# A change to a kernel

A Trainium2 kernel in raw Bass. Each change is traced through the code before it is run; then its result is given, and at the end why.

## The inputs

From the reference program:

~~~python
kernel_name = 'mk_gps_d1_gnn_r8_894e48'
~~~

The reference program's inputs, by name, type and shape:

~~~text
x: float32 [12500, 256]
src: int32 [212500]
dst: int32 [212500]
L0_gnn_W_gcn: float32 [256, 256]
L0_gnn_b_gcn: float32 [256]
L0_gnn_W_V: float32 [256, 256]
L0_mix_w_qkv: float32 [1536, 256]
L0_mix_w_out: float32 [256, 512]
L0_mix_b_out: float32 [256]
L0_ffn_sW1: float32 [256, 256]
L0_ffn_sb1: float32 [256]
L0_ffn_sW2: float32 [256, 128]
L0_ffn_sb2: float32 [128]
L0_ffn_sW3: float32 [128, 256]
L0_ffn_sb3: float32 [256]
L0_ffn_eW1: float32 [4, 256, 128]
L0_ffn_eb1: float32 [4, 128]
L0_ffn_eW2: float32 [4, 128, 64]
L0_ffn_eb2: float32 [4, 64]
L0_ffn_eW3: float32 [4, 64, 256]
L0_ffn_eb3: float32 [4, 256]
L0_ffn_gW: float32 [256, 4]
L0_ffn_gb: float32 [4]
~~~

## The kernel

This version passes the check below. Parts that the changes do not touch are left out, as marked.

~~~python
import math
from contextlib import ExitStack
import concourse.bass as bass
import numpy as np
from concourse import mybir
from concourse.bass import ds
F32, BF16, I32 = mybir.dt.float32, mybir.dt.bfloat16, mybir.dt.int32
ALU = mybir.AluOpType
ACT = mybir.ActivationFunctionType
AX = mybir.AxisListType.X
N, E = 12500, 212500
P = 128
NT = -(-N // P)
NPAD = NT * P
LAST = N - (NT - 1) * P
D = 256
K = 7
GE = K * P
NG = E // GE
TAILT = -(-(E - NG * GE) // P)
ET = NG * K + TAILT
W = 64
ZN = NPAD + W
HEADS, DH = 8, 64
INNER = HEADS * DH
NP = NT // 2
CH = 7
NCH = NT // CH
GP1 = NT
GPP = 3
NPL = (NG - GP1) // GPP
EPS_LN = 1e-5
EPS_NRM = 1e-12
BETA = 0.1
R9 = 3 * 3 * 5
LB = 8
WH = -(-W // LB) + 1
DA = -(-NPAD // (LB * P))
BG = 3
NB = NG // BG
NCA = 12
T_ACT = 3
NWEIGHTS = 18
def wait(e, sem, value):
    if isinstance(value, int) and value <= 0:
        return
    e.wait_ge(sem, value)
def build(nc, x, src_t, dst_t, dst_rows, w_kvT, w_q, w_oT, w_V, w_gcn, b_gcn, b_out, sW1, eW1, sW2, eW2,
          sW3, eW3, gW, gb, h_bias, o_bias, c_ident, c_iota, c_rank, c_limit, c_pick, c_parts, c_low, c_trash, out):
    table = nc.dram_tensor("table", (NPAD, 3 * D), BF16, kind="Internal").ap()
    zsum = nc.dram_tensor("zsum", (NPAD + P, D), F32, kind="Internal").ap()
    ctx = ExitStack()
    with ctx:
        def sb(name, shape, dt=F32):
            return ctx.enter_context(nc.sbuf_tensor(name, shape, dt))
        def sem(name):
            return ctx.enter_context(nc.semaphore(name))
        zT = sb("zT", [P, 2, ZN])
        G = sb("G", [P, 2 * K, 3 * D], BF16)
# ... lines 60 to 162 left out
        pb = [ctx.enter_context(nc.psum_tensor(f"bank{i}", [P, 512], F32)) for i in range(8)]
        AGG = [pb[s][:, 0:2 * W].rearrange("p (c w) -> p c w", c=2) for s in range(2)]
        S = {n: sem("s_" + n) for n in (
# ... lines 166 to 170 left out
            "rs stand_v stand_p stand_s xf0 xf1 xf2 xf3 xfpad tf ttr ttf ag p12 vv ssq rr y st nb u tru ut gates lg eg gap ed w5 wt wtc "
            "h1 h1e wb h2 h2e h2w pout oo st0 st1 "
            "g_idx g_gat g_e g_ch g_sum g_copy g_sc g_zero g_clear g_ztr g_zld g_zcp g_oh g_ab g_dps").split()}
        def stand(e):
            e.sem_inc(S[{"Pool": "stand_p", "SP": "stand_s"}.get(e.engine.name, "stand_v")], 1)
        def first_columns(of, engine, most):
            return nc.values_load_multi_w_load_instructions(
                of, [engine], min_val=0, max_val=most,
                skip_runtime_bounds_check_because="destinations are nodes, and the table ends past them")[1]
        def sp_group_idx(sp, g, it, s, k=K):
            wait(sp, S[f"gat{s}"], it * (16 * K))
            stand(sp)
            sp.dma_start(idx[:, s, 0:k], src_t[:, ds(g * K, k)]).then_inc(S[f"idx{s}"], 16)
# ... lines 184 to 191 left out
        def dve_onehot(dve, g, s, k=K):
            wait(dve, S["agg"], g - 1)
            nc.vector.tensor_tensor(oh[:, s, 0:k, :],
                                    dloc[:, ds(g * K, k)].unsqueeze(2).to_broadcast([P, k, W]),
                                    iota_w[:, :].unsqueeze(1).to_broadcast([P, k, W]),
                                    ALU.is_equal).then_inc(S["oh"], 1)
        def pe_group(pe, g, it, s, k=K):
            pe.wait_ge(S[f"gat{s}"], it * (16 * K) + 16 * k)
            pe.wait_ge(S["oh"], g + 1)
            wait(pe, S["acc"], g - 1)
            for j in range(k):
                for part in range(3):
                    for c in range(2):
                        o_ = part * D + c * P
                        last = nc.tensor.matmul(AGG[s][:, c, :], G[:, s * K + j, o_:o_ + P], oh[:, s, j, :],
                                                start=(j == 0 and part == 0 and c == 0),
                                                stop=(j == k - 1 and part == 2 and c == 1),
                                                skip_group_check=True)
            last.then_inc(S["agg"], 1)
        def dve_group_add(dve, g, s):
            dve.wait_ge(S["agg"], g + 1)
            wait(dve, S["acc"], g)
            b, = first_columns(base_i[0:1, ds(g, 1)], mybir.EngineType.DVE, NPAD)
            win = zT[:, :, ds(b, W)]
            nc.vector.tensor_tensor(win, win, AGG[s], ALU.add).then_inc(S["acc"], 1)
        def dve_polish(dve, v, guess, tmp, to, sem_, at_):
            V = nc.vector
# ... lines 219 to 224 left out
        KPS = (2, 7)
        def sp_kv_x(sp, i, s, last=False):
            wait(sp, S["td"], 2 * i - 2)
            stand(sp)
            if last:
                sp.wait_ge(S["xkpad"], 1)
            rows = LAST if last else P
            sp.dma_start(xk[0:rows, s, :], x[ds(i * P, rows), :]).then_inc(S[f"xk{s}"], 16)
        def act_kv_scale(act, i, it, s):
            act.wait_ge(S[f"xk{s}"], it * 16 + 16)
            wait(act, S["hth"], i - 1)
            nc.scalar.activation(tk[:, s, :], xk[:, s, :], ACT.Identity, scale=c_[:, ds(i, 1)],
                                 bias=cb[:, ds(i, 1)]).then_inc(S["td"], 1)
            nc.scalar.activation(dk[:, s, :], xk[:, s, :], ACT.Identity, scale=cD[:, ds(i, 1)],
                                 bias=cbD[:, ds(i, 1)]).then_inc(S["td"], 1)
        def pe_kv_transpose(pe, i, s):
            pe.wait_ge(S["td"], 2 * i + 2)
            wait(pe, S["tt"], i)
            for c in range(2):
                last = nc.tensor.transpose(pb[6][:, c * P:c * P + P],
                                           tk[:, s, c * P:c * P + P], ident[:, :])
            last.then_inc(S["tr"], 1)
        def act_kv_transposed(act, i, s):
            act.wait_ge(S["tr"], i + 1)
            wait(act, S["v_ps"], i - 1)
            nc.scalar.activation(ttk[:, s, :, :], pb[6][:, 0:256].rearrange(
                "p (c n) -> p c n", c=2), ACT.Copy).then_inc(S["tt"], 1)
# ... lines 252 to 272 left out
        def act_kv_norm(act, i):
            act.wait_ge(S["chain_kv"], 7 * i + 3)
            nc.scalar.activation(kn, pr, ACT.Ln).then_inc(S["kn"], 1)
            act.wait_ge(S["kn"], 2 * i + 1)
            nc.scalar.activation(kr, kn, ACT.Exp, scale=-0.5).then_inc(S["kn"], 1)
# ... lines 278 to 302 left out
        def pe_hth(pe, i, s):
            nc.tensor.matmul(pb[5][:, 0:256], tk[:, s, 0:P], dk[:, s, :], start=False, stop=False,
                             skip_group_check=True)
            nc.tensor.matmul(pb[5][:, 256:384], tk[:, s, P:D], dk[:, s, P:D], start=False, stop=False,
                             skip_group_check=True).then_inc(S["hth"], 1)
        def sp_mid(sp):
            sp.dma_start(wv_m, w_V.rearrange("(c p) n -> p c n", p=P)).then_inc(S["mid_w"], 16)
            sp.dma_start(wq_m, w_q.rearrange("(h p) n -> p h n", p=P)).then_inc(S["mid_w"], 16)
            sp.dma_start(wo_m, w_oT.rearrange("(h p) n -> p h n", p=P)).then_inc(S["mid_w"], 16)
# ... lines 312 to 368 left out
        def act_a_scale(act, j, it, s):
            wait(act, S["ttr"], 2 * j)
            for t in range(2):
                act.wait_ge(S[f"xf{2 * s + t}"], it * 16 + 16)
                nc.scalar.activation(tf[:, t, :], xf[:, 2 * s + t, :], ACT.Identity,
                                     scale=c_[:, ds(2 * j + t, 1)],
                                     bias=cb[:, ds(2 * j + t, 1)]).then_inc(S["tf"], 1)
        def pe_a_transpose(pe, j):
            for t in range(2):
                pe.wait_ge(S["tf"], 2 * j + t + 1)
                wait(pe, S["vv"], 4 * j)
                for c in range(2):
                    last = nc.tensor.transpose(pb[2][:, t * 256 + c * P:t * 256 + c * P + P],
                                               tf[:, t, c * P:c * P + P], ident[:, :])
                last.then_inc(S["ttr"], 1)
        def act_a_transposed(act, j):
            wait(act, S["p12"], 2 * j)
            for t in range(2):
                act.wait_ge(S["ttr"], 2 * j + 2)
                nc.scalar.activation(ttf[:, t, :], pb[2][:, t * 256:t * 256 + 256],
                                     ACT.Copy).then_inc(S["ttf"], 1)
# ... lines 390 to 398 left out
        def pe_a(pe, j, t):
# ... lines 400 to 408 left out
            last.then_inc(S["p12"], 1)
        def dve_a_v(dve, j):
            for t in range(2):
                n = 2 * j + t
                dve.wait_ge(S["p12"], 2 * j + 2)
                wait(dve, S["rr"], 2 * j)
                nc.vector.scalar_tensor_tensor(vv[:, t, :], bB[:, :], dsq[:, ds(n, 1)], pb[2][:, t * D:t * D + D],
                                               ALU.mult, ALU.add).then_inc(S["vv"], 1)
                dve.wait_ge(S["vv"], 2 * n + 1)
                nc.vector.scalar_tensor_tensor(vv[:, t, :], pb[3 + t][:, 0:D], deg[:, ds(n, 1)], vv[:, t, :],
                                               ALU.mult, ALU.add).then_inc(S["vv"], 1)
# ... lines 420 to 429 left out
        NCOLS = 24
        NST = 12
# ... lines 432 to 461 left out
        def dve_a_y3(dve, j):
            dve.wait_ge(S["rs"], 4 * j + 4)
            wait(dve, S["u"], 2 * j)
            dve_polish(dve, vr, rs1, nt_, rstd, S["st"], NST * j + 9)
            nc.vector.scalar_tensor_tensor(nb_, mvf[:, :, 0], -1.0, rstd, ALU.mult, ALU.mult).then_inc(S["nb"], 1)
        def act_a_norm1(act, j):
            act.wait_ge(S["st"], NST * j + 1)
            nc.scalar.activation(rs0, lo, ACT.Ln, scale=2.0 ** 20).then_inc(S["rs"], 1)
            act.wait_ge(S["rs"], 4 * j + 1)
            nc.scalar.activation(rs0, rs0, ACT.Exp, scale=-0.5, bias=lnb[:, :]).then_inc(S["rs"], 1)
        def act_a_norm2(act, j):
            act.wait_ge(S["st"], NST * j + 9)
            nc.scalar.activation(rs1, vr, ACT.Ln).then_inc(S["rs"], 1)
            act.wait_ge(S["rs"], 4 * j + 3)
            nc.scalar.activation(rs1, rs1, ACT.Exp, scale=-0.5).then_inc(S["rs"], 1)
        def act_a_u(act, j, s):
            wait(act, S["tru"], j)
            act.wait_ge(S["nb"], j + 1)
            for t in range(2):
                nc.scalar.activation(uu[:, t, :], yy[:, s, t, :], ACT.Identity, scale=rstd[:, t:t + 1],
                                     bias=nb_[:, t:t + 1]).then_inc(S["u"], 1)
        def pe_b_transpose(pe, j):
            pe.wait_ge(S["u"], 2 * j + 2)
            wait(pe, S["h2w"], 2 * j)
            for t in range(2):
                for c in range(2):
                    last = nc.tensor.transpose(pb[5][:, c * 256 + t * P:c * 256 + t * P + P],
                                               uu[:, t, c * P:c * P + P], ident[:, :])
            last.then_inc(S["tru"], 1)
        def act_b_transposed(act, j):
            act.wait_ge(S["tru"], j + 1)
            wait(act, S["h1"], 6 * j)
            nc.scalar.activation(uT, pb[5][:, :].rearrange("p (c n) -> p c n", c=2),
                                 ACT.Copy).then_inc(S["ut"], 1)
        H1PS = [pb[b][:, h * 256:h * 256 + 256] for b in (6, 7, 6) for h in range(2)]
        H2PS = [pb[7][:, 0:256], pb[7][:, 256:512], pb[6][:, 0:256]]
        WBPS = [pb[5][:, 0:256], pb[5][:, 256:512]]
        OPS = [pb[7][:, 0:256], pb[7][:, 256:512]]
        GPS = pb[5][:, 0:8].rearrange("p (t e) -> p t e", t=2)
        WTPS = pb[5][0:R9, 0:256]
        def pe_b_gates(pe, j):
            pe.wait_ge(S["ut"], j + 1)
            for t in range(2):
                for c in range(2):
                    last = nc.tensor.matmul(GPS[:, t, :], uT[:, c, t * P:t * P + P], gw[:, c, :],
                                            start=(c == 0), stop=(c == 1))
            last.then_inc(S["gates"], 1)
        def pe_b_first(pe, j, ms):
            for m in ms:
                if m == 0:
                    wait(pe, S["oo"], 2 * j)
                if m == 4:
                    pe.wait_ge(S["h1e"], 6 * j + 2)
                for c in range(2):
                    last = nc.tensor.matmul(H1PS[m], w1[:, c, m, :], uT[:, c, :],
                                            start=(c == 0), stop=(c == 1))
                last.then_inc(S["h1"], 1)
        def act_b_first(act, j, ms):
            for m in ms:
                act.wait_ge(S["h1"], 6 * j + m // 2 * 2 + 2)
                if m == 0:
                    wait(act, S["h2"], 3 * j)
                nc.scalar.activation(h1[:, m, :], H1PS[m], ACT.Relu, bias=hb[:, m:m + 1]).then_inc(S["h1e"], 1)
        NGATE = 21
        def dve_b_gate1(dve, j):
            ga = S["gap"]
            dve.wait_ge(S["gates"], j + 1)
            nc.vector.tensor_tensor(lg, GPS, gbB[:, :].rearrange("p (t e) -> p t e", t=2),
                                    ALU.add).then_inc(ga, 1)
            dve.wait_ge(ga, NGATE * j + 1)
            nc.vector.tensor_reduce(v2[0], lg, AX, ALU.max).then_inc(ga, 1)
            dve.wait_ge(ga, NGATE * j + 2)
            nc.vector.tensor_tensor(lg, lg, v2[0].unsqueeze(2).to_broadcast([P, 2, 4]),
                                    ALU.subtract).then_inc(ga, 1)
        def act_b_gate1(act, j):
            act.wait_ge(S["gap"], NGATE * j + 3)
            nc.scalar.activation(e_g, lg, ACT.Exp).then_inc(S["eg"], 1)
        def dve_b_gate2(dve, j):
            ga = S["gap"]
            n = [3]
            def chain(ins):
                ins.then_inc(ga, 1)
                n[0] += 1
                dve.wait_ge(ga, NGATE * j + n[0])
            V = nc.vector
            rk = rank[:, :].rearrange("p (t e) -> p t e", t=2)
            def bc(v):
                return v.unsqueeze(2).to_broadcast([P, 2, 4])
            dve.wait_ge(S["eg"], j + 1)
            chain(V.tensor_reduce(v2[1], e_g, AX, ALU.add))
            chain(V.reciprocal(v2[2], v2[1]))
            chain(V.tensor_tensor(gt, e_g, bc(v2[2]), ALU.mult))
            chain(V.tensor_reduce(v2[3], gt, AX, ALU.max))
            chain(V.tensor_tensor(t8, gt, bc(v2[3]), ALU.is_equal))
            chain(V.tensor_tensor(t8, t8, rk, ALU.mult))
            chain(V.tensor_reduce(v2[4], t8, AX, ALU.max))
            chain(V.tensor_tensor(o1, rk, bc(v2[4]), ALU.is_equal))
            chain(V.scalar_tensor_tensor(g2, o1, -4.0, gt, ALU.mult, ALU.add))
            chain(V.tensor_reduce(v2[5], g2, AX, ALU.max))
            V.tensor_tensor(v2[7], v2[5], v2[3], ALU.subtract).then_inc(S["lg"], 1)
            chain(V.tensor_tensor(t8, g2, bc(v2[5]), ALU.is_equal))
            chain(V.tensor_tensor(t8, t8, rk, ALU.mult))
            chain(V.tensor_reduce(v2[6], t8, AX, ALU.max))
            chain(V.tensor_tensor(o2, rk, bc(v2[6]), ALU.is_equal))
            assert n[0] == NGATE - 4
        def act_b_gate2(act, j):
            act.wait_ge(S["lg"], j + 1)
            nc.scalar.activation(v2[8], v2[7], ACT.Exp).then_inc(S["ed"], 1)
        def dve_b_gate3(dve, j):
            ga = S["gap"]
            V = nc.vector
            def bc(v):
                return v.unsqueeze(2).to_broadcast([P, 2, 4])
            dve.wait_ge(S["ed"], j + 1)
            V.tensor_scalar(v2[11], v2[8], 1.0, None, ALU.add).then_inc(ga, 1)
            dve.wait_ge(ga, NGATE * j + NGATE - 3)
            V.reciprocal(v2[9], v2[11]).then_inc(ga, 1)
            dve.wait_ge(ga, NGATE * j + NGATE - 2)
            V.tensor_tensor(o1, o1, bc(v2[9]), ALU.mult).then_inc(ga, 1)
            V.tensor_tensor(v2[10], v2[8], v2[9], ALU.mult).then_inc(ga, 1)
            dve.wait_ge(ga, NGATE * j + NGATE)
            V.tensor_tensor(o2, o2, bc(v2[10]), ALU.mult).then_inc(S["w5"], 1)
            dve.wait_ge(S["w5"], 6 * j + 1)
            V.tensor_tensor(w5[:, :, 0:4], o1, o2, ALU.add).then_inc(S["w5"], 1)
            dve.wait_ge(S["w5"], 6 * j + 2)
            wait(dve, S["wt"], j)
            def thrice(v):
                return v.unsqueeze(2).to_broadcast([P, 2, 3, 5])
            V.tensor_copy(w9[:, :, 0], thrice(w5)).then_inc(S["w5"], 1)
            dve.wait_ge(S["w5"], 6 * j + 3)
            V.tensor_tensor(w5r, w5, w9[:, :, 0, 0], ALU.subtract).then_inc(S["w5"], 1)
            dve.wait_ge(S["w5"], 6 * j + 4)
            V.tensor_copy(w9[:, :, 1], thrice(w5r)).then_inc(S["w5"], 1)
            dve.wait_ge(S["w5"], 6 * j + 5)
            V.tensor_tensor(w9[:, :, 2], thrice(w5r), w9[:, :, 1], ALU.subtract).then_inc(S["w5"], 1)
        def pe_b_weights(pe, j):
            pe.wait_ge(S["w5"], 6 * j + 6)
            for t in range(2):
                last = nc.tensor.matmul(WTPS[:, t * P:t * P + P], w9[:, t].rearrange("p i j e -> p (i j e)"),
                                        ident_b[:, :], start=True, stop=True)
            last.then_inc(S["wt"], 1)
        def dve_b_weights(dve, j):
            dve.wait_ge(S["wt"], j + 1)
            wait(dve, S["pout"], 2 * j)
            nc.vector.tensor_copy(wT[0:R9, :], WTPS).then_inc(S["wtc"], 1)
        def pe_b_second(pe, j):
            pe.wait_ge(S["wtc"], j + 1)
            pe.wait_ge(S["h1e"], 6 * j + 6)
            for r in range(2):
                last = nc.tensor.matmul(WBPS[r], pick_b[:, r, :], wT[0:R9, :], start=True, stop=True)
            last.then_inc(S["wb"], 1)
            for c in range(2):
                last = nc.tensor.matmul(H2PS[0], w2s[:, c, :], h1[:, c, :], start=(c == 0), stop=(c == 1))
            last.then_inc(S["h2"], 1)
            for r in range(2):
                for e in range(2):
                    last = nc.tensor.matmul(H2PS[1 + r][e * 64:e * 64 + 64, :], w2e[:, 2 * r + e, :],
                                            h1[:, 2 + 2 * r + e, :], start=True, stop=True)
                last.then_inc(S["h2"], 1)
        def act_b_second(act, j):
            wait(act, S["pout"], 2 * j)
            for m in range(3):
                act.wait_ge(S["h2"], 3 * j + max(m, 1) + 1)
                nc.scalar.activation(h2[:, m, :], H2PS[m], ACT.Relu, bias=hb[:, 6 + m:7 + m]).then_inc(S["h2e"], 1)
        def dve_b_second(dve, j):
            dve.wait_ge(S["wb"], j + 1)
            for r in range(2):
                dve.wait_ge(S["h2e"], 3 * j + 2 + r)
                nc.vector.tensor_tensor(h2[:, 1 + r, :], h2[:, 1 + r, :], WBPS[r], ALU.mult).then_inc(S["h2w"], 1)
        def pe_b_out(pe, j):
            pe.wait_ge(S["h2e"], 3 * j + 3)
            pe.wait_ge(S["h2w"], 2 * j + 2)
            for t in range(2):
                o_ = t * P
                nc.tensor.matmul(OPS[t], h2[:, 0, o_:o_ + P], w3[:, 0, :], start=True, stop=False)
                nc.tensor.matmul(OPS[t], wT[0:R9, o_:o_ + P], ob9[:, :], start=False, stop=False)
                for r in range(2):
                    last = nc.tensor.matmul(OPS[t], h2[:, 1 + r, o_:o_ + P], w3[:, 1 + r, :],
                                            start=False, stop=(r == 1))
                last.then_inc(S["pout"], 1)
        def dve_b_out(dve, j, it, s):
            wait(dve, S[f"st{s}"], it * 32)
            for t in range(2):
                dve.wait_ge(S["pout"], 2 * j + 2)
                nc.vector.tensor_tensor(oo[:, s, t, :], yy[:, s, t, :], OPS[t], ALU.add).then_inc(S["oo"], 1)
        def sp_b_out(sp, j, s, last=False):
            for t in range(2):
                sp.wait_ge(S["oo"], 2 * j + t + 1)
                stand(sp)
                rows = LAST if last and t == 1 else P
                sp.dma_start(out[ds((2 * j + t) * P, rows), :], oo[0:rows, s, t, :]).then_inc(S[f"st{s}"], 16)
        g_row_i = arena[:, 5400:5528].bitcast(I32)
        g_row, g_cmp = arena[:, 5528:5656], arena[:, 5656:5784]
        g_eq = arena[:, 5784:5848].bitcast(BF16)
        g_sum, g_z = arena[:, 5848:6104], arena[:, 6104:6360]
        g_dst, g_cnt, g_tgt = arena[:, 6360:6361], arena[:, 6361:6362], arena[:, 6362:6363]
        g_tgt_i = arena[:, 6363:6364].bitcast(I32)
        trash, low = arena[:, 6364:6365], arena[:, 6400:6528]
        free = zflat[:, 18000:18000 + 4 * ET]
        g_hi_i, g_lo_i = free[:, 0:ET].bitcast(I32), free[:, ET:2 * ET].bitcast(I32)
        g_hi, g_lo = free[:, 2 * ET:3 * ET], free[:, 3 * ET:4 * ET]
        GD = 11
        g_oha = G[:, 0:4, :].rearrange("p k f -> p (k f)")[:, 0:GD * P].rearrange("p (k n) -> p k n", k=GD)
        g_ohb = G[:, 4:8, :].rearrange("p k f -> p (k f)")[:, 0:GD * P].rearrange("p (k n) -> p k n", k=GD)
        deg_dram = nc.dram_tensor("deg_dram", (1, DA * P * LB), F32, kind="Internal").ap()
        def tiles_in_pairs(engine, step):
            step(0, 0, 0)
            step(1, 0, 1)
            with engine.Fori(1, NP - 1) as it:
                step(it * 2, it, 0)
                step(it * 2 + 1, it, 1)
            step(NT - 2, NP - 1, 0)
            step(NT - 1, NP - 1, 1)
        def pairs_with_groups(engine, step):
            step(0, 0, 0)
            step(1, 0, 1)
            with engine.Fori(1, NPL // 2 - 1) as it:
                step(it * 2, it, 0)
                step(it * 2 + 1, it, 1)
            step(NPL - 2, NPL // 2 - 1, 0)
            step(NPL - 1, NPL // 2 - 1, 1)
        def pairs_alone(engine, step):
            step(0, 0, 0)
            step(1, 0, 1)
            with engine.Fori(1, NP // 2 - 1) as it:
                step(it * 2, it, 0)
                step(it * 2 + 1, it, 1)
            for j in range(NP - 3, NP):
                step(j, j // 2, j % 2)
        def group_at(j, it, s, n):
            return j * GPP + (GP1 + n), it * GPP + (GP1 + GPP * s + n) // 2, (GPP * s + n) % 2
        def choose(engine, fast, general):
            engine.wait_ge(S["flag"], 1)
            f = engine.value_load(flag_i[0:1, 0:1], min_val=0, max_val=1)
            with engine.If(f == 0):
                fast()
            with engine.Else():
                general()
        NSPLIT = 6
        def constant(i, value):
            return isinstance(i, int) and i == value
        block = ctx.enter_context(nc.Block())
        a_var, a_gd, a_gs, a_gn, a_di, a_sd, a_rn, a_m, a_t = (
            arena[:, 8700 + 100 * k:8700 + 100 * k + NT] for k in range(9))
        @block.sync
        def _(sp):
            sp.dma_start(dst_i, dst_t).then_inc(S["dst"], 16)
            for to, of in ((lim, c_limit), (ident[:, :], c_ident), (iota[:, :], c_iota.to_broadcast([P, P])),
                           (rank[:, :], c_rank.to_broadcast([P, 8]))):
                sp.dma_start(to, of).then_inc(S["const"], 16)
            def load_chunk(c, it, s):
                wait(sp, S[f"xuse{s}"], it)
                stand(sp)
                sp.dma_start(xc[:, s, :, :], x[ds(c * (CH * P), CH * P), :].rearrange(
                    "(k p) d -> p k d", p=P)).then_inc(S[f"xin{s}"], 16)
            def reload_chunk(c, s):
                if constant(c, 0) or constant(c, 1):
                    sp.wait_ge(S[f"xuse{s}"], NCH // 2)
                else:
                    sp.wait_ge(S["t_ra"], c * T_ACT - T_ACT)
                    sp.wait_ge(S["t_rp"], c * (CH - T_ACT) - (CH - T_ACT))
                stand(sp)
                if constant(c, NCH - 1):
                    load_last()
                else:
                    sp.dma_start(xc[:, s, :, :], x[ds(c * (CH * P), CH * P), :].rearrange(
                        "(k p) d -> p k d", p=P)).then_inc(S[f"xin{s}"], 16)
            def load_last():
                c = NCH - 1
                sp.dma_start(xc[:, 1, 0:CH - 1, :], x[c * CH * P:c * CH * P + (CH - 1) * P, :].rearrange(
                    "(k p) d -> p k d", p=P)).then_inc(S["xin1"], 16)
                sp.dma_start(xc[0:LAST, 1, CH - 1, :], x[(NT - 1) * P:N, :]).then_inc(S["xin_last"], 16)
            load_chunk(0, 0, 0)
            load_chunk(1, 0, 1)
            with sp.Fori(1, NCH // 2 - 1) as it:
                load_chunk(it * 2, it, 0)
                load_chunk(it * 2 + 1, it, 1)
            load_chunk(NCH - 2, NCH // 2 - 1, 0)
            sp.wait_ge(S["xpad"], 1)
            load_last()
            loads = ((wkv[:, :, :], w_kvT.rearrange("(c p) n -> p c n", p=P)),
                     (wg[:, :, :], w_gcn.rearrange("(c p) n -> p c n", p=P)),
                     (bB[:, :], b_gcn.to_broadcast([P, D])), (boB[:, :], b_out.to_broadcast([P, D])),
                     (gbB[:, 0:4], gb.to_broadcast([P, 4])), (gbB[:, 4:8], gb.to_broadcast([P, 4])),
                     (hb[:, :], h_bias), (ob[:, :], o_bias), (pick[:, :, :], c_pick), (parts[:, :], c_parts),
# ... lines 747 to 756 left out
            def degrees():
                sp.wait_ge(S["deg_q"], 1)
                sp.dma_start(deg_dram.rearrange("o (a p l) -> (o p) a l", p=P, l=LB),
                             deg_q.rearrange("p (a l) -> p a l", l=LB)).then_inc(S["deg_row"], 16)
                sp.wait_ge(S["deg_row"], 16)
                sp.dma_start(deg_98, deg_dram[:, 0:NPAD].rearrange("o (n p) -> (o n) p", p=P)).then_inc(
                    S["deg_98"], 16)
            choose(sp, degrees, lambda: sp.nop())
            def store_chunk(c, s):
                sp.wait_ge(S["t_lo"], c + 1)
                stand(sp)
                sp.dma_start(table[ds(c * (CH * P), CH * P), :].rearrange("(k p) f -> p k f", p=P),
                             tb[:, s, :, :]).then_inc(S[f"t_out{s}"], 16)
# ... lines 770 to 781 left out
            def load_kv(i, s):
                if not constant(i, NT - 2) and not constant(i, NT - 1):
                    sp_kv_x(sp, i + 2, s, constant(i, NT - 3))
            def pairs_end(j):
                if j + 2 < NP:
                    sp_a(sp, j + 2, j % 2, j + 2 == NP - 1)
                sp_b_out(sp, j - 1, (j - 1) % 2)
# ... lines 789 to 792 left out
                def step(i, it, s):
                    load_kv(i, s)
                    sp_group_idx(sp, i + 2, it + 1, s)
# ... lines 796 to 806 left out
                def pair(j, it, s):
                    sp_a(sp, j + 2, s)
                    for n in range(GPP):
                        g, turn, slot = group_at(j, it, s, n)
                        sp_group_idx(sp, g + 2, turn + 1, slot)
                        if n == 0 and not constant(j, 0):
                            sp_b_out(sp, j - 1, 1 - s)
# ... lines 814 to 836 left out
                def tile(i):
                    wait(sp, S["g_sc"], i * 16)
                    stand(sp)
                    sp.dma_start(idx[:, 0, 0:1], src_t[:, ds(i, 1)], allow_slow_non_contiguous=True).then_inc(S["g_idx"], 16)
                    sp.dma_start(idx[:, 0, 1:2], dst_t[:, ds(i, 1)], allow_slow_non_contiguous=True).then_inc(S["g_idx"], 16)
                    sp.dma_start(g_row_i, dst_rows[ds(i, 1), :].to_broadcast([P, P])).then_inc(S["g_idx"], 16)
# ... lines 843 to 846 left out
                def back(n):
                    wait(sp, S["g_ztr"], n)
                    stand(sp)
                    sp.dma_start(g_z, zsum[ds(n * P, P), :]).then_inc(S["g_zld"], 16)
# ... lines 851 to 947 left out
        def _(act):
            def sums(c, it, s):
                n = [0]
                def step(ins):
                    ins.then_inc(S["ast"], 1)
                    n[0] += 1
                def settle():
                    act.wait_ge(S["ast"], c * (2 * CH + 3) + n[0])
# ... lines 956 to 978 left out
            def t_first(c, it, s):
                act.wait_ge(S["t_ra"], c * T_ACT + T_ACT)
                act.wait_ge(S["t_rp"], c * (CH - T_ACT) + (CH - T_ACT))
                wait(act, S[f"t_out{s}"], it * 16)
                nc.scalar.activation(tb[:, s, :, 0:D], tc[:, s, :, :], ACT.Copy).then_inc(S["t_hi"], 1)
            def t_second(c, s):
                act.wait_ge(S["t_r1"], c + 1)
                nc.scalar.activation(tb[:, s, :, D:2 * D], rc, ACT.Copy).then_inc(S["t_mid"], 1)
# ... lines 987 to 992 left out
            def guess(v, to, scale=1.0, bias=0.0):
                nc.scalar.activation(to, v, ACT.Ln, scale=scale).then_inc(S["colg"], 1)
                n[0] += 1
                act.wait_ge(S["colg"], n[0])
                nc.scalar.activation(to, to, ACT.Exp, scale=-0.5, bias=bias).then_inc(S["colg"], 1)
                n[0] += 1
# ... lines 999 to 1022 left out
            def kv(i, it, s):
                if not constant(i, NT - 1):
                    act_kv_transposed(act, i + 1, 1 - s)
                act_kv(act, i, s)
                if not (constant(i, NT - 1) or constant(i, NT - 2)):
                    act_kv_scale(act, i + 2, it + 1, s)
                act_kv_norm(act, i)
# ... lines 1030 to 1038 left out
            def pair(j, it, s):
                more = not constant(j, NP - 1)
                act_b_transposed(act, j)
                act_b_gate1(act, j)
                if more and not constant(j, NP - 2):
                    act_a_scale(act, j + 2, it + 1, s)
                act_b_gate2(act, j)
                act_b_first(act, j, (0, 1, 2, 3))
                if more:
                    act_a_relu(act, j + 1)
                act_b_first(act, j, (4, 5))
                if more:
                    act_a_norm1(act, j + 1)
                act_b_second(act, j)
                if more:
                    if not constant(j, NP - 2):
                        act_a_transposed(act, j + 2)
# ... lines 1056 to 1065 left out
            def fast():
                keys()
                pairs_with_groups(act, pair)
                for j in range(NPL, NP):
                    pair(j, j // 2, j % 2)
            def general():
                keys()
                pairs_alone(act, pair)
            choose(act, fast, general)
        @block.vector
        def _(dve):
            V = nc.vector
            def chain(signal):
                n = [0]
                def run(ins):
                    ins.then_inc(S[signal], 1)
                    n[0] += 1
                    dve.wait_ge(S[signal], n[0])
                return run
# ... lines 1085 to 1135 left out
                def counted(b, s, n=BG):
                    dve.wait_ge(S["deg_ps"], b + 1)
                    for k in range(BG):
                        wait(dve, S[f"deg_add{k}"], b - 1)
                    V.tensor_copy(counts[:, s, 0:n * WH], pb[s][0:LB, 0:n * WH]).then_inc(S["deg_cp"], 1)
# ... lines 1141 to 1167 left out
                def onehots(i):
                    wait(dve, S["g_dps"], i)
                    for of, to, n in ((g_hi, g_oha, NT), (g_lo, g_ohb, P)):
                        V.tensor_tensor(to[:, :, 0:n], of[:, ds(i * GD, GD)].unsqueeze(2).to_broadcast([P, GD, n]),
                                        iota[:, 0:n].unsqueeze(1).to_broadcast([P, GD, n]),
                                        ALU.is_equal).then_inc(S["g_oh"], 1)
                onehots(0)
                with dve.Fori(1, ET // GD) as i:
                    onehots(i)
            choose(dve, degrees_onehots, degrees_general)
            def stats(c):
                s, n = c % 2, (c - NCA + 1) * CH
                dve.wait_ge(S[f"xin{s}"], c // 2 * 16 + 16)
                for k in range(CH):
                    V.bn_stats(bns[:, k, :], xc[:, s, k, :]).then_inc(S["bn"], 1)
                dve.wait_ge(S["bn"], n)
                stand(dve)
                for k in range(CH):
                    V.bn_aggr(bna[:, k, :], bns[:, k, :]).then_inc(S["bna"], 1)
                dve.wait_ge(S["bna"], n)
                V.tensor_copy(stat[:, c * CH:(c + 1) * CH, :], bna[:, :, :]).then_inc(S[f"xuse{s}"], 1)
                dve.wait_ge(S[f"xuse{s}"], c // 2 + 1)
            dve.wait_ge(S["xuse1"], NCH // 2 - 1)
            V.memset(xc[:, 1, CH - 1, :], 0.0).then_inc(S["xpad"], 1)
            for c in range(NCA, NCH):
                if c == NCH - 1:
                    dve.wait_ge(S["xin_last"], 16)
                stats(c)
            dve.wait_ge(S["ast"], NCA * (2 * CH + 3))
            dve.wait_ge(S["weights"], 16 * NWEIGHTS)
            wh = wkv[:, :, :].rearrange("p c (h d) -> p (c h) d", d=DH)
            step = chain("wcent")
            step(V.tensor_reduce(wmean, wh, AX, ALU.add))
            step(V.tensor_scalar(wmean, wmean, 1.0 / DH, None, ALU.mult))
            step(V.tensor_tensor(wh, wh, wmean.unsqueeze(2).to_broadcast([P, 32, DH]), ALU.subtract))
            mean, var = stat[:, :, 0], stat[:, :, 1]
            n = [0]
            def step(ins):
                ins.then_inc(S["cols"], 1)
                n[0] += 1
                dve.wait_ge(S["cols"], n[0])
            def polish(v, guess, to):
                dve_polish(dve, v, guess, a_t, to, S["cols"], n[0])
                n[0] += 3
            step(V.tensor_scalar(a_var, var, EPS_LN, None, ALU.add))
            dve.wait_ge(S["colg"], 2)
            polish(a_var, a_gs, a_sd)
            step(V.tensor_tensor(a_t, var, a_sd, ALU.mult))
            step(V.scalar_tensor_tensor(a_t, a_t, float(D), a_sd, ALU.mult, ALU.mult))
            step(V.tensor_scalar(a_m, a_t, EPS_NRM ** 2, None, ALU.max))
            dve.wait_ge(S["colg"], 4)
            polish(a_m, a_gn, a_rn)
            step(V.tensor_tensor(a_m, a_m, a_rn, ALU.mult))
            choose(dve, degrees_collect, lambda: dve.nop())
            dve.wait_ge(S["deg_t"], 2)
            V.tensor_scalar(deg[:, :], pb[6][:, 0:NT], 1.0, None, ALU.add).then_inc(S["deg_c"], 1)
            dve.wait_ge(S["deg_c"], 1)
            dve.wait_ge(S["colg"], 6)
            polish(deg[:, :], a_gd, a_di)
            step(V.tensor_tensor(dsq[:, :], deg[:, :], a_di, ALU.mult))
            step(V.tensor_tensor(q[:, :], a_m, dsq[:, :], ALU.mult))
            step(V.tensor_tensor(q2[:, :], q[:, :], q[:, :], ALU.mult))
            step(V.tensor_scalar(q264[:, :], q2[:, :], 1.0 / DH, None, ALU.mult))
            step(V.tensor_scalar(tiny2[:, :], deg[:, :], EPS_NRM ** 2, None, ALU.mult))
            step(V.tensor_tensor(a_t, a_sd, a_rn, ALU.mult))
            step(V.tensor_tensor(c_[:, :], a_t, a_di, ALU.mult))
            step(V.scalar_tensor_tensor(cb[:, :], mean, -1.0, c_[:, :], ALU.mult, ALU.mult))
            step(V.tensor_tensor(cD[:, :], c_[:, :], deg[:, :], ALU.mult))
            step(V.tensor_tensor(cbD[:, :], cb[:, :], deg[:, :], ALU.mult))
            assert n[0] == NCOLS, n[0]
            def rest(c, s):
                dve.wait_ge(S["t_hi"], c + 1)
                wait(dve, S["t_lo"], c)
                V.tensor_tensor(rc, tc[:, s, :, :], tb[:, s, :, 0:D], ALU.subtract).then_inc(S["t_r1"], 1)
            def third(c, s):
                dve.wait_ge(S["t_mid"], c + 1)
                V.tensor_tensor(tb[:, s, :, 2 * D:3 * D], rc, tb[:, s, :, D:2 * D],
                                ALU.subtract).then_inc(S["t_lo"], 1)
            rest(0, 0)
            third(0, 0)
            rest(1, 1)
            third(1, 1)
            with dve.Fori(1, NCH // 2) as it:
                for s in range(2):
                    rest(it * 2 + s, s)
                    third(it * 2 + s, s)
            dve.wait_ge(S["t_lo"], NCH)
            def clear():
                V.memset(bd, 0.0).then_inc(S["zero_l"], 1)
                step = chain("split")
                part = ks[0:R9, 0, 0:P].bitcast(BF16)
                step(V.tensor_copy(ident_b[:, :], ident[:, :]))
                step(V.tensor_copy(pick_b[:, :, :], pick[:, :, :]))
                for i in range(3):
                    step(V.tensor_copy(part, ob[:, :]))
                    if i == 0:
                        step(V.tensor_scalar(ob9[:, :], part, parts[:, 0:1], None, ALU.mult))
                    else:
                        step(V.scalar_tensor_tensor(ob9[:, :], part, parts[:, i:i + 1], ob9[:, :], ALU.mult, ALU.add))
                    if i < 2:
                        step(V.tensor_tensor(ob[:, :], ob[:, :], part, ALU.subtract))
                dve.wait_ge(S["zclear"], NCH)
            def pad_kv(i):
                if constant(i, NT - 3):
                    dve.wait_ge(S["td"], 2 * (NT - 2))
                    V.memset(xk[:, 1, :], 0.0).then_inc(S["xkpad"], 1)
            def pad_a(j):
                if constant(j, NP - 3):
                    dve.wait_ge(S["y"], 6 * (NP - 2))
                    V.memset(xf[:, 1, :], 0.0).then_inc(S["xfpad"], 1)
            def pairs_begin(groups):
                dve_a_sum(dve, 0, groups)
                dve_a_v(dve, 0)
                dve_a_y1(dve, 0, 0)
                dve_a_y2(dve, 0, 0)
                dve_a_stats(dve, 0, 0)
                dve_a_y3(dve, 0)
                dve_a_sum(dve, 1, groups)
            def tiles(kv):
                kv(0, 0, 0)
                kv(1, 0, 1)
                with dve.Fori(1, NP - 2) as it:
                    kv(it * 2, it, 0)
                    kv(it * 2 + 1, it, 1)
                for i in range(NT - 4, NT):
                    kv(i, i // 2, i % 2)
            def pair(j, it, s, grouped):
                more = not constant(j, NP - 1)
                g0 = group_at(j, it, s, 0)[0]
                slot = s
                pad_a(j)
                dve_b_gate1(dve, j)
                dve_b_gate2(dve, j)
                dve_b_gate3(dve, j)
                if grouped:
                    dve_group_add(dve, g0, slot)
                    dve_onehot(dve, g0 + 2, slot)
                dve_b_weights(dve, j)
                if more:
                    dve_a_v(dve, j + 1)
                if grouped:
                    dve_group_add(dve, g0 + 1, 1 - slot)
                    dve_onehot(dve, g0 + 3, 1 - slot)
                if more:
                    dve_a_y1(dve, j + 1, 1 - s)
                    dve_a_y2(dve, j + 1, 1 - s)
                dve_b_second(dve, j)
                if more:
                    dve_a_stats(dve, j + 1, 1 - s)
                    dve_a_y3(dve, j + 1)
                if grouped:
                    dve_group_add(dve, g0 + 2, slot)
                    dve_onehot(dve, g0 + 4, slot, TAILT if constant(j, NPL - 1) else K)
                if more and not constant(j, NP - 2):
                    dve_a_sum(dve, j + 2, g0 + 3 if grouped else None)
                dve_b_out(dve, j, it, s)
            def fast():
                clear()
                dve_onehot(dve, 0, 0)
                def kv(i, it, s):
                    dve_onehot(dve, i + 1, 1 - s)
                    pad_kv(i)
                    dve_kv(dve, i, s)
                    dve_group_add(dve, i, s)
                tiles(kv)
                dve_mid(dve)
                dve_onehot(dve, GP1 + 1, (GP1 + 1) % 2)
                pairs_begin(GP1)
                pairs_with_groups(dve, lambda j, it, s: pair(j, it, s, True))
                dve_group_add(dve, NG - 1, 0)
                dve_group_add(dve, NG, 1)
                dve.wait_ge(S["acc"], NG + 1)
                for j in range(NPL, NP):
                    pair(j, j // 2, j % 2, False)
            def general():
                V.memset(tc[:, 0, :, :], 0.0).then_inc(S["g_zero"], 1)
                dve.wait_ge(S["zclear"], NCH)
                dve.wait_ge(S["g_clear"], 16 * (NCH + 3))
                def tile(i):
                    ch = [0]
                    def step(ins):
                        ins.then_inc(S["g_ch"], 1)
                        ch[0] += 1
                        dve.wait_ge(S["g_ch"], i * 7 + ch[0])
                    dve.wait_ge(S["g_idx"], i * 48 + 48)
                    step(V.tensor_copy(g_row, g_row_i))
                    step(V.tensor_copy(g_dst, idx[:, 0, 1:2]))
                    V.tensor_scalar(g_eq, g_row, g_dst, None, ALU.is_equal).then_inc(S["g_e"], 1)
                    step(V.scalar_tensor_tensor(g_cmp, g_row, g_dst, low, ALU.is_equal, ALU.mult))
                    step(V.tensor_reduce(g_cnt, g_cmp, AX, ALU.max))
                    step(V.tensor_tensor(g_tgt, trash, g_dst, ALU.subtract))
                    step(V.scalar_tensor_tensor(g_tgt, g_tgt, g_cnt, g_dst, ALU.mult, ALU.add))
                    step(V.tensor_copy(g_tgt_i, g_tgt))
                    dve.wait_ge(S["g_sum"], i + 1)
                    V.tensor_copy(g_sum, pb[0][:, 0:D]).then_inc(S["g_copy"], 1)
                tile(0)
                with dve.Fori(1, ET) as i:
                    tile(i)
                def back(n):
                    dve.wait_ge(S["g_ztr"], n + 1)
                    V.tensor_copy(zT[:, :, ds(n * P, P)],
                                  pb[1][:, 0:D].rearrange("p (c n) -> p c n", c=2)).then_inc(S["g_zcp"], 1)
                back(0)
                with dve.Fori(1, NT) as n:
                    back(n)
                dve.wait_ge(S["g_zcp"], NT)
                clear()
                def kv(i, it, s):
                    pad_kv(i)
                    dve_kv(dve, i, s)
                tiles(kv)
                dve_mid(dve)
                pairs_begin(None)
                pairs_alone(dve, lambda j, it, s: pair(j, it, s, False))
            choose(dve, fast, general)
        @block.tensor
        def _(pe):
            T = nc.tensor
            pe.wait_ge(S["consts_made"], 3)
            pe.wait_ge(S["base_f"], 2)
            T.matmul(pb[7][:, 0:NG + 1], ones[0:1, :], base_f, start=True, stop=True).then_inc(S["base_b"], 1)
            pe.wait_ge(S["base_f"], 5)
            T.matmul(pb[6][:, 0:NG + 1], ones[0:1, :], high_f, start=True, stop=True).then_inc(S["base_b"], 1)
            pe.wait_ge(S["const"], 64)
            pe.wait_ge(S["range_v"], 1)
            T.transpose(pb[7][0:1, 256:256 + P], mx[:, 2:3], ident[:, :]).then_inc(S["range_t"], 1)
            def degrees_fast():
                def count(b, s, groups=BG, k=K):
                    pe.wait_ge(S["deg_oh"], b * 2 + (NSPLIT + 2))
                    wait(pe, S["deg_cp"], b - 1)
                    for g in range(groups):
                        for j in range(k):
                            last = T.matmul(pb[s][0:LB, g * WH:(g + 1) * WH], oh_lo[:, s, g * K + j, :],
                                            oh_hi[:, s, g * K + j, :], start=(j == 0), stop=(j == k - 1))
                    last.then_inc(S["deg_ps"], 1)
                count(0, 0)
                count(1, 1)
                with pe.Fori(1, NB // 2) as it:
                    count(it * 2, 0)
                    count(it * 2 + 1, 1)
                count(NB - 1, 0)
                count(NB, 1, 1, TAILT)
                pe.wait_ge(S["deg_sum"], BG - 1)
                for a in range(DA):
                    last = T.transpose(pb[6][:, a * LB:(a + 1) * LB], deg_8[:, 0, a * P:(a + 1) * P],
                                       ident[0:LB, 0:LB])
                last.then_inc(S["deg_t"], 1)
                pe.wait_ge(S["deg_98"], 16)
                T.transpose(pb[6][:, 0:NT], deg_98, ident[0:NT, 0:NT]).then_inc(S["deg_t"], 1)
            def degrees_general():
                def count(i):
                    pe.wait_ge(S["g_oh"], i * 2 + 2)
                    for k in range(GD):
                        last = T.matmul(pb[6][:, 0:NT], g_ohb[:, k, :], g_oha[:, k, 0:NT], start=first and k == 0,
                                        stop=False, skip_group_check=True)
                    last.then_inc(S["g_dps"], 1)
                first = True
                count(0)
                first = False
                with pe.Fori(1, ET // GD) as i:
                    count(i)
                pe.wait_ge(S["g_dps"], ET // GD)
                T.nop().then_inc(S["deg_t"], 2)
            choose(pe, degrees_fast, degrees_general)
            def start_sums():
                pe.wait_ge(S["zero_l"], 1)
                pe.wait_ge(S["wcent"], 3)
                for bank in (4, 5):
                    T.matmul(pb[bank][:, :], bd[:, 0, :], wkv[:, 0, 0:INNER], start=True, stop=False,
                             skip_group_check=True).then_inc(S["psum0"], 1)
                pe_kv_transpose(pe, 0, 0)
            def tiles(grouped):
                def kv(i, it, s):
                    if not constant(i, NT - 1):
                        pe_kv_transpose(pe, i + 1, 1 - s)
                    pe_kv(pe, i, s)
                    if not constant(i, 0):
                        pe_dots(pe, i - 1, 1 - s)
                    pe_hth(pe, i, s)
                    if grouped:
                        pe_group(pe, i, it, s)
                tiles_in_pairs(pe, kv)
                pe_dots(pe, NT - 1, 1)
            def pair(j, it, s, grouped):
                more = not constant(j, NP - 1)
                at_ = [group_at(j, it, s, n) for n in range(GPP)]
                if more:
                    pe_a(pe, j + 1, 0)
                pe_b_gates(pe, j)
                if grouped:
                    pe_group(pe, *at_[0])
                if more:
                    pe_a(pe, j + 1, 1)
                pe_b_first(pe, j, (0, 1))
                if grouped:
                    pe_group(pe, *at_[1])
                pe_b_first(pe, j, (2, 3, 4, 5))
                pe_b_weights(pe, j)
                pe_b_second(pe, j)
                if more and not constant(j, NP - 2):
                    pe_a_transpose(pe, j + 2)
                if grouped:
                    pe_group(pe, *at_[2])
                pe_b_out(pe, j)
                if more:
                    pe_b_transpose(pe, j + 1)
            def fast():
                start_sums()
                tiles(True)
                pe_mid(pe)
                pe_a_transpose(pe, 0)
                for t in range(2):
                    pe_a(pe, 0, t)
                pe_a_transpose(pe, 1)
                pe_b_transpose(pe, 0)
                pairs_with_groups(pe, lambda j, it, s: pair(j, it, s, True))
                pe_group(pe, NG - 1, NG // 2, 0)
                pe_group(pe, NG, NG // 2, 1, TAILT)
                for j in range(NPL, NP):
                    pair(j, j // 2, j % 2, False)
            def general():
                def tile(i):
                    pe.wait_ge(S["g_gat"], i * 16 + 16)
                    pe.wait_ge(S["g_e"], i + 1)
                    wait(pe, S["g_copy"], i)
                    for part in range(3):
                        last = T.matmul(pb[0][:, 0:D], g_eq, G[:, 0, part * D:part * D + D],
                                        start=(part == 0), stop=(part == 2))
                    last.then_inc(S["g_sum"], 1)
                tile(0)
                with pe.Fori(1, ET) as i:
                    tile(i)
                def back(n):
                    pe.wait_ge(S["g_zld"], n * 16 + 16)
                    wait(pe, S["g_zcp"], n)
                    for c in range(2):
                        last = T.transpose(pb[1][:, c * P:c * P + P], g_z[:, c * P:c * P + P], ident[:, :])
                    last.then_inc(S["g_ztr"], 1)
                back(0)
                with pe.Fori(1, NT) as n:
                    back(n)
                start_sums()
                tiles(False)
                pe_mid(pe)
                pe_a_transpose(pe, 0)
                for t in range(2):
                    pe_a(pe, 0, t)
                pe_a_transpose(pe, 1)
                pe_b_transpose(pe, 0)
                pairs_alone(pe, lambda j, it, s: pair(j, it, s, False))
            choose(pe, fast, general)
def kernel(x, src, dst, L0_gnn_W_gcn, L0_gnn_b_gcn, L0_gnn_W_V, L0_mix_w_qkv, L0_mix_w_out, L0_mix_b_out,
           L0_ffn_sW1, L0_ffn_sb1, L0_ffn_sW2, L0_ffn_sb2, L0_ffn_sW3, L0_ffn_sb3, L0_ffn_eW1, L0_ffn_eb1,
           L0_ffn_eW2, L0_ffn_eb2, L0_ffn_eW3, L0_ffn_eb3, L0_ffn_gW, L0_ffn_gb):
    import concourse.bacc as _bacc
    from concourse.bass_utils import run_bass_kernel_spmd as _run
    def edge_tiles(a, fill):
        a = np.asarray(a)
        whole = a[:NG * GE].reshape(NG, P, K).transpose(1, 0, 2).reshape(P, NG * K)
        tail = np.full(TAILT * P, fill, a.dtype)
        tail[:E - NG * GE] = a[NG * GE:]
        return np.concatenate([whole, tail.reshape(TAILT, P).T], axis=1)
    dst_t = edge_tiles(dst, N)
    limit = np.zeros((1, NG + 1), np.float32)
    for j in range(NPL):
        for n in range(GPP):
            limit[0, GP1 + GPP * j + n] = 2 * P * (j + 2)
    limit[0, GP1 + GPP * NPL:] = 2 * P * (NPL + 2)
    pick = np.zeros((3, 3, 5, 2, P), np.float32)
    which = np.zeros((3, 3, 5, 3), np.float32)
    for i in range(3):
        which[:, i, :, i] = 1.0
    for e in range(4):
        pick[:, 0, e, e // 2, (e % 2) * 64:(e % 2) * 64 + 64] = 1.0
    w_qkv = np.asarray(L0_mix_w_qkv)
    arrays = {
        "x": x, "src_t": edge_tiles(src, 0), "dst_t": dst_t, "dst_rows": dst_t.T,
        "w_kvT": w_qkv[INNER:].T, "w_q": w_qkv[:INNER], "w_oT": np.asarray(L0_mix_w_out).T,
        "w_V": L0_gnn_W_V, "w_gcn": L0_gnn_W_gcn, "b_gcn": np.asarray(L0_gnn_b_gcn)[None],
        "b_out": np.asarray(L0_mix_b_out)[None], "sW1": L0_ffn_sW1, "eW1": L0_ffn_eW1, "sW2": L0_ffn_sW2,
        "eW2": L0_ffn_eW2, "sW3": L0_ffn_sW3, "eW3": np.asarray(L0_ffn_eW3).reshape(4 * 64, D),
        "gW": L0_ffn_gW, "gb": np.asarray(L0_ffn_gb)[None],
        "h_bias": np.concatenate([np.asarray(a).reshape(-1, P) for a in (
            L0_ffn_sb1, L0_ffn_eb1, L0_ffn_sb2, L0_ffn_eb2)], axis=0).T,
        "o_bias": np.tile(np.concatenate([np.asarray(L0_ffn_eb3), np.asarray(L0_ffn_sb3)[None]], axis=0), (9, 1)),
        "c_ident": np.eye(P, dtype=np.float32), "c_iota": np.arange(P, dtype=np.float32)[None],
        "c_rank": np.array([[4, 3, 2, 1, 4, 3, 2, 1]], np.float32), "c_limit": limit, "c_pick": pick.reshape(R9, 2, P),
        "c_parts": which.reshape(R9, 3),
        "c_low": np.tril(np.ones((P, P), np.float32), -1),
        "c_trash": (NPAD + np.arange(P, dtype=np.float32))[:, None],
    }
    nc = _bacc.Bacc("TRN2", target_bir_lowering=False, num_devices=1)
    feed, args = {}, []
    for name, a in arrays.items():
        a = np.ascontiguousarray(a)
        feed[f"in_{name}"] = a
        args.append(nc.dram_tensor(f"in_{name}", a.shape, mybir.dt.from_np(a.dtype), kind="ExternalInput").ap())
    args.append(nc.dram_tensor("out_rows", (N, D), F32, kind="ExternalOutput").ap())
    build(nc, *args)
    return _run(nc, [feed], core_ids=[0]).results[0]["out_rows"]
~~~

## The check

Each version is built for the chip and then run in the instruction-level simulator with its race detector on. The run must end, and the outputs must be finite and agree with the reference within bounds. A version can fail by a data race, a semaphore race, a deadlock, NaN or inf, wrong values, a read of memory that it has not written, or a refusal by the build. The simulator fills memory that was never written with NaN and refuses most reads of bytes that still belong to an earlier tile.

## Change 1, to the kernel above

~~~diff
--- before.py
+++ after.py
@@ -606,13 +606,14 @@
             nc.vector.tensor_copy(wT[0:R9, :], WTPS).then_inc(S["wtc"], 1)
         def pe_b_second(pe, j):
             pe.wait_ge(S["wtc"], j + 1)
-            pe.wait_ge(S["h1e"], 6 * j + 6)
             for r in range(2):
                 last = nc.tensor.matmul(WBPS[r], pick_b[:, r, :], wT[0:R9, :], start=True, stop=True)
             last.then_inc(S["wb"], 1)
+            pe.wait_ge(S["h1e"], 6 * j + 4)
             for c in range(2):
                 last = nc.tensor.matmul(H2PS[0], w2s[:, c, :], h1[:, c, :], start=(c == 0), stop=(c == 1))
             last.then_inc(S["h2"], 1)
+            pe.wait_ge(S["h1e"], 6 * j + 6)
             for r in range(2):
                 for e in range(2):
                     last = nc.tensor.matmul(H2PS[1 + r][e * 64:e * 64 + 64, :], w2e[:, 2 * r + e, :],
@@ -1299,12 +1300,12 @@
                 dve_b_gate1(dve, j)
                 dve_b_gate2(dve, j)
                 dve_b_gate3(dve, j)
+                if more:
+                    dve_a_v(dve, j + 1)
                 if grouped:
                     dve_group_add(dve, g0, slot)
                     dve_onehot(dve, g0 + 2, slot)
                 dve_b_weights(dve, j)
-                if more:
-                    dve_a_v(dve, j + 1)
                 if grouped:
                     dve_group_add(dve, g0 + 1, 1 - slot)
                     dve_onehot(dve, g0 + 3, 1 - slot)
@@ -1461,8 +1462,8 @@
                 pe_b_first(pe, j, (0, 1))
                 if grouped:
                     pe_group(pe, *at_[1])
+                pe_b_weights(pe, j)
                 pe_b_first(pe, j, (2, 3, 4, 5))
-                pe_b_weights(pe, j)
                 pe_b_second(pe, j)
                 if more and not constant(j, NP - 2):
                     pe_a_transpose(pe, j + 2)
~~~

### Trace

1. The diff, hunk by hunk.
 - `pe_b_second`: the single wait `h1e >= 6j+6` at the top becomes `h1e >= 6j+4` before the H2PS[0] matmuls and `6j+6` before the H2PS[1], H2PS[2] matmuls. The WBPS matmuls (bank 5) keep only the `wtc` wait. Banks 5, 6, 7; tiles h1, wT.
 - Vector `pair`: `dve_a_v(j+1)` moves ahead of `dve_group_add(g0)`, `dve_onehot(g0+2)` and `dve_b_weights`. Banks 2, 3, 4 are read, vv is written; waits p12, rr, vv.
 - Tensor `pair`: `pe_b_weights` moves ahead of `pe_b_first(2..5)`. Bank 5 (WTPS), tile w9; wait w5, signal wt.

2. Does H2PS[0] start too early at `6j+4`? H2PS[0] is `pb[7][:, 0:256]`, the bytes of H1PS[2]; H1PS[3] is the other half of bank 7. The one signaller of h1e is ACT, once per m in order 0..5. For j=0, value 4 means m=0..3 have left PSUM, so no reader remains on bank 7. The operands `h1[:, 0]`, `h1[:, 1]` are m=0,1. ACT may still be reading m=4,5, which are in bank 6. Another bank, hence no collision.

3. H2PS[1] is the upper half of bank 7 and H2PS[2] is `pb[6][:, 0:256]`, the bytes of m=4. Both follow `6j+6`, which also covers `h1[:, 2..5]`. ACT reads H2PS[0] only at `h2 >= 3j+2`, after H2PS[1] is written to the same bank; m=2 waits for 3j+3. At j=48 the values are 292, 294, 146, 147: the same pattern.

4. Does WBPS lose a needed order? It reads `wT` and `pick_b` and writes bank 5. `wtc >= j+1` means the DVE copy of WTPS is finished. The other bank 5 readers ahead of WBPS in the same pair are the uT copy (`ut >= j+1` before gates) and the gates add, which precedes w5 on DVE's chain.

5. Is bank 5 free for WTPS at its earlier place? `pe.wait_ge(S["w5"], 6 * j + 6)` follows gate1 through `gap`, so GPS has been read. uT was copied before. The previous pair's WBPS readers were waited for by `h2w` in `pe_b_transpose`. w9 is complete at the sixth w5, and its next overwrite waits for wt. `pe_b_first(2..5)` touches banks 6 and 7 only, so WTPS survives until the copy.

6. Can PE now stop at w5 for ever? PE order for j=0: pe_a(1,0), gates, group 98, pe_a(1,1), first(0,1), group 99, weights, first(2..5). w5 needs gate1, eg, gate2, ed, gate3. ACT gives eg and ed before `act_b_first`, so neither depends on m=2..5. Between them `act_a_scale(2)` waits `ttr >= 4`, from pairs 0 and 1, transposed before the loop, and its xf load; for general j it asks 2j+4, issued in trip j-1. No cycle.

7. Can DVE stop at the moved `dve_a_v(1)`? It asks `p12 >= 4` and `rr >= 2`. The second belongs to the previous pair's relu by its count; `act_a_relu` is left out. p12 comes from pe_a(1,1), behind group 98, which needs `oh >= 99` and `acc >= 97`, from earlier DVE work. Group 99 needs `oh >= 100` and `acc >= 98`: one-hots 98 and 99 and add 97 precede this trip. Neither needs add 98, the one now behind a_v. For j=15, g0=143: group 144 needs acc 143, oh 145, likewise earlier. Group g0+2 needs acc g0+1 and oh g0+3, which DVE reaches after a_v without any later PE work.

8. Is `dve_b_weights` blocked? wt follows group g0+1 on PE, already shown reachable; pout 2j is the previous pair. Then wtc releases `pe_b_second`. ACT's relu(j+1) gets vv earlier than before, then does m=4,5.

9. Banks in a_v: `p12 >= 2j+4` requires both pe_a parts of pair j+1, so banks 2 to 4 have no writer; the next `pe_a_transpose(j+2)` waits `vv >= 4j+8`, both tiles finished. vv reuse is behind rr. At j=48 `more` is false, so there is no `dve_a_v` to move; the ungrouped tail drops the group calls.

10. `pe_a`, `act_a_relu`, `sp_a` and `pool_group` are left out, but the order of their calls is unchanged on their engines. The riskiest new access is H2PS[0] into bank 7 before m=4,5 are read, closed by `pe.wait_ge(S["h1e"], 6 * j + 4)`. No printed fault remains; a pass is expected.

Verdict before the run: it passes the check (chance of passing: 92 in 100).

### Result

The version passed the check.

## Why change 1 passed

A near version failed with a data race:

~~~text
PsumBankConflict: PSUM bank conflict (core 0): Activation READ(bank7) and the earlier PE WRITE(bank7) both use PSUM bank 7, partitions 0-31, and nothing orders them: the earlier instruction is PE instruction #7123 and engine Activation is only synchronized with PE instructions through #7115.
Prior Instruction I-8072 :  PE Matmult out=[dt.float32@bank7_set:[[512, 128], [1, 256]]] in=[dt.float32@arena_set+6144:[[9856, 128], [1, 256]], dt.float32@w2s_set+128:[[256, 128], [1, 128]]] start_tensor_calc=False stop_tensor_calc=True tile_size=(128, 128) tile_position=(0, 0)  update:S[s_h2]++1
[cut]
~~~

From that version to this one:

~~~diff
--- before.py
+++ after.py
@@ -607,8 +607,8 @@
         def pe_b_second(pe, j):
             pe.wait_ge(S["wtc"], j + 1)
-            pe.wait_ge(S["h1e"], 6 * j + 2)
             for r in range(2):
                 last = nc.tensor.matmul(WBPS[r], pick_b[:, r, :], wT[0:R9, :], start=True, stop=True)
             last.then_inc(S["wb"], 1)
+            pe.wait_ge(S["h1e"], 6 * j + 4)
             for c in range(2):
                 last = nc.tensor.matmul(H2PS[0], w2s[:, c, :], h1[:, c, :], start=(c == 0), stop=(c == 1))
~~~

The tightest place is bank 7. `H2PS[0]` is `pb[7][:, 0:256]`, the same bytes as `H1PS[2]`, and `H1PS[3]` is the bank's other half. ACT reads both in `act_b_first` and signals `h1e` once per m, so `pe.wait_ge(S["h1e"], 6 * j + 4)` holds the `H2PS[0]` matmuls until m=0 to 3 have been read. The m=4, 5 reads still open are in bank 6, and `6 * j + 6` precedes the bank 6 write of `H2PS[2]`.

The near version waited for `6 * j + 2` at the top of `pe_b_second`, and for no more before the `H2PS[0]` matmuls, which covers m=0 and 1 only. Its message has PE writing bank 7 with operand `w2s_set` and `update:S[s_h2]++1`, which is the `H2PS[0]` matmul, and an Activation read of bank 7 that is ordered with PE only through #7115, not #7123. The reading instruction is not printed; likely it is the Relu of m=2 or 3.

The deciding rule is in the message and in the Trainium skill's PSUM page: two engines may not use one bank and the same 32 partitions unordered. On the chip, if the two accesses overlap in time, this raises an error and can damage data. The early WBPS matmuls use bank 5 and need `wtc` alone.

The trace in hindsight. Step 2 decided it: value 4 means m=0 to 3 are read, and the remaining reads are in bank 6. The near run confirms that two fewer increments are not enough. Recounted: 6·48+4 = 292, 6·48+6 = 294, 3·48+2 = 146, 3·48+3 = 147; g0 for j=15 is 98+45 = 143; `p12 >= 2j+4` and `vv >= 4j+8` for pair j+1 and its successor are right. Step 7 took `rr` from the left-out `act_a_relu`, and step 10 names other unseen bodies; the pass settles in the simulator that the moved `dve_a_v` and `pe_b_weights` make no cycle.

To carry over. When one PE wait is split into smaller counts, list which PSUM bank each count's signaller has finished reading, and compare it with the bank of the next matmul, other halves of that bank included.
